# A change to a kernel

A Trainium2 kernel in raw Bass. Each change is traced through the code before it is run; then its result is given, and at the end why.

## The inputs

From the reference program:

~~~python
kernel_name = 'mk_perceiver_d1_seqx_r2_412ca3'
~~~

The reference program's inputs, by name, type and shape:

~~~text
x: float32 [16, 64, 512]
ctx_1024: float32 [16, 512, 512]
mask_BxS2_bf1: bool [16, 512]
L0_xattn_g_x: float32 [512]
L0_xattn_b_x: float32 [512]
L0_xattn_g_l: float32 [512]
L0_xattn_b_l: float32 [512]
L0_xattn_w_q: float32 [512, 512]
L0_xattn_w_kv: float32 [512, 1024]
L0_xattn_w_out: float32 [512, 512]
L0_xattn_g_o: float32 [512]
L0_xattn_b_o: float32 [512]
L0_attn_Wq: float32 [512, 512]
L0_attn_Wk: float32 [512, 512]
L0_attn_Wv: float32 [512, 512]
L0_attn_Wo: float32 [512, 512]
L0_attn_lambda_q1: float32 [32]
L0_attn_lambda_k1: float32 [32]
L0_attn_lambda_q2: float32 [32]
L0_attn_lambda_k2: float32 [32]
L0_attn_ln_w: float32 [64]
L0_attn_ln_b: float32 [64]
L0_ffn_w_gate: float32 [1408, 512]
L0_ffn_w_up: float32 [1408, 512]
L0_ffn_w_down: float32 [512, 1408]
~~~

## The kernel

This version passes the check below. Parts that the changes do not touch are left out, as marked.

~~~python
import math
from contextlib import ExitStack
import numpy as np
import concourse.bass as bass
from concourse import mybir
F32 = mybir.dt.float32
F32R = mybir.dt.float32r
BF16 = mybir.dt.bfloat16
U8 = mybir.dt.uint8
U16 = mybir.dt.uint16
U32 = mybir.dt.uint32
ALU = mybir.AluOpType
ACT = mybir.ActivationFunctionType
AX = mybir.AxisListType
P = 128
NB, LQ, S, D = 16, 64, 512, 512
# ... lines 17 to 19 left out
C = D // P
CS = S // P
# ... lines 22 to 25 left out
HALF = 512
# ... lines 27 to 37 left out
HEAD_ROWS = (slice(0, 64), slice(64, 128))
# ... lines 39 to 42 left out
QK_BUFFERS = 2 * C
# ... lines 44 to 58 left out
        self.engine, self.passed = engine, {}
    def wait_ge(self, sem, value):
        if value > self.passed.get(id(sem), 0):
            self.engine.wait_ge(sem, value)
            self.passed[id(sem)] = value
class Ring:
    def __init__(self, banks, uses, took):
        self.banks, self.uses, self.took, self.at = banks, uses, took, 0
    def take(self, unit):
        bank = self.banks[self.at % len(self.banks)]
        self.at += 1
        self.uses[bank] += 1
        self.took[unit] = (bank, self.uses[bank])
# ... lines 72 to 87 left out
        for slot in range(8):
# ... lines 89 to 119 left out
def perceiver(nc, a, out):
    ctx = ExitStack()
    with ctx:
        def sem(name):
            return ctx.enter_context(nc.semaphore(name))
        def sems(name, n):
            return [sem(f"{name}{i}") for i in range(n)]
        def sb(scope, name, shape, dt=F32):
            return scope.enter_context(nc.sbuf_tensor("sb_" + name, shape, dt))
        psum = ctx.enter_context(nc.psum_tensor("ps_banks", [P, 8, 512], F32))
# ... lines 130 to 151 left out
        cols = sb(ctx, "cols", [P, 4, C])
# ... lines 153 to 182 left out
        ln_hi, ln_lo = [None] * 2, [None] * 2
# ... lines 184 to 189 left out
        ln_t = [sb(stage_a, f"a_lnT{i}", [P, HALF]) for i in range(2)]
# ... lines 191 to 196 left out
        shift_l = sb(stage_a, "a_shift_l", [P, C])
# ... lines 198 to 207 left out
        q_pack = [sb(stage_b, f"qpack{i}", [P, C, 2, P], F32R) for i in range(2)]
        vl_pack = [sb(stage_b, f"vlpack{i}", [P, D]) for i in range(2)]
        probs = [sb(stage_b, f"probs{i}", [P, S + LQ]) for i in range(2)]
        p_t = [sb(stage_b, f"probsT{i}", [P, CS + 1, P]) for i in range(2)]
# ... lines 212 to 246 left out
        e_sb = [sb(stage_d, f"e_sb{i}", [P, 2 * H, LQ]) for i in range(2)]
# ... lines 248 to 303 left out
        filled, drained = sems("filled", 8), sems("drained", 8)
        consts_landed, row_consts_landed = sem("consts_landed"), sem("row_consts_landed")
        x_landed = sems("x_landed", 5)
        wq_landed = sems("wq_landed", C)
# ... lines 308 to 311 left out
        ln_hi_done, ln_lo_done = sem("ln_hi_done"), sem("ln_lo_done")
# ... lines 313 to 315 left out
        qk_spilled, last_keys_spilled = sems("qk_spilled", QK_BUFFERS), sem("last_keys_spilled")
        vl_spilled = sems("vl_spilled", 2)
        mask_landed, pack_landed = sems("mask_landed", 2), sems("pack_landed", 2)
# ... lines 319 to 321 left out
        shift_l_ready, gb_scaled, gb_hi_split, gb_lo_split = (
            sem(n) for n in ("shift_l_ready", "gb_scaled", "gb_hi_split", "gb_lo_split"))
        ones_set, bq_summed = sem("ones_set"), sem("bq_summed")
        mean_spilled, shift_v_landed = (sem(n) for n in ("mean_spilled", "shift_v_landed"))
        mean_landed = sems("mean_landed", 2)
        w_folded, wz_hi_split, wz_lo_split = sem("w_folded"), sem("wz_hi_split"), sem("wz_lo_split")
        w_out_hi_split, w_out_lo_split = sem("w_out_hi_split"), sem("w_out_lo_split")
        w_in_landed, w_spilled = sems("w_in_landed", 2), sem("w_spilled")
        b_zeroed, p_zeroed, q_zeroed = sem("b_zeroed"), sem("p_zeroed"), sems("q_zeroed", 2)
        lam_exped, lam_ready, lnw_ready = (sem(n) for n in ("lam_exped", "lam_ready", "lnw_ready"))
        lam_dots = sem("lam_dots")
        z_hi_done, z_split = sem("z_hi_done"), sem("z_split")
        k_hi_done, k_split = sem("k_hi_done"), sem("k_split")
        scored, s_maxed, exped, row_inverted, p_normed, mask_ready = (
            sem(n) for n in ("scored", "s_maxed", "exped", "row_inverted", "p_normed", "mask_ready"))
# ... lines 337 to 339 left out
        x_again_landed = sems("x_again_landed", 2)
        w_quantised, wt_hi_done = sem("w_quantised"), sem("wt_hi_done")
        sign_w, sign_z, sign_h = ((sem(f"signed_{n}"), sem(f"sign_used_{n}")) for n in "wzh")
        d_w_landed = sems("d_w_landed", 4)
        y_normed, y_hi_done = sem("y_normed"), sem("y_hi_done")
        d_w_hi_done, d_w_lo_done = sem("d_w_hi_done"), sem("d_w_lo_done")
        by_cos_done, roped = sems("by_cos_done", 2), sems("roped", 2)
        d_scored, d_maxed, d_exped, a_ready = sem("d_scored"), sem("d_maxed"), sem("d_exped"), sem("a_ready")
        o_sq_summed, o_scaled, t_half_done = sem("o_sq_summed"), sem("o_scaled"), sem("t_half_done")
        wgu_landed, wdn_landed = sems("wgu_landed", NP), sem("wdn_landed")
# ... lines 350 to 354 left out
        uses, took = [0] * 8, {}
        WIDE = S + LQ
        s_space = [psum[:, j:j + 2, 0:WIDE // 2] for j in range(2)]
        def o_space(r, n):
            return psum[r, 3, n * LQ:(n + 1) * LQ]
        def keys(b):
            return slice(0, WIDE) if b % 2 == 0 else slice(LQ, LQ + WIDE)
        def latent_keys(b):
            return slice(0, LQ) if b % 2 == 0 else slice(LQ + S, 2 * LQ + S)
        context_keys = slice(LQ, LQ + S)
        def chunk(b, k):
            at = LQ * (b % 2 == 0)
            if k == CS:
                return slice(0, LQ) if at else slice(S, WIDE)
            return slice(at + k * P, at + (k + 1) * P)
        def joint(m):
            return (0, slice(0, PIECES[0][1])) if m == 0 else (0, slice(PIECES[0][1], JOINT)) if m == 1 else (1, slice(0, D))
        block = ctx.enter_context(nc.Block())
        @block.tensor
        def tensor_program(e):
            on = Once(e)
            ring, ring_a = Ring([4, 5, 6, 7], uses, took), Ring(list(range(8)), uses, took)
            def claim(unit, banks=None):
                bank, nth = (banks or ring).take(unit)
                if nth > 1:
                    on.wait_ge(drained[bank], nth - 1)
                return bank
            def transposes(bank, sources):
                for k, s in enumerate(sources):
                    m = e.transpose(psum[:, bank, k * P:(k + 1) * P], s, ident[:, :])
                return m
            def turn_latents(half, c):
                on.wait_ge(consts_landed, 32)
                on.wait_ge(x_normed, 4 * (half + 1))
                bank = claim(("lnT", half, c), ring_a)
# ... lines 390 to 394 left out
            def turn_first_latents():
                on.wait_ge(consts_landed, 32)
                banks = [claim(("lnT", 0, c), ring_a) for c in range(C)]
                for k in range(4):
                    on.wait_ge(x_normed, k + 1)
                    for c, bank in enumerate(banks):
                        m = e.transpose(psum[:, bank, k * P:(k + 1) * P], x_in[:, k, c * P:(c + 1) * P], ident[:, :])
                        if k == 3:
                            m.then_inc(filled[bank])
# ... lines 404 to 410 stand in the diff
                    for n, bank in enumerate(banks):
                        cs = slice(n * P, (n + 1) * P)
                        for i, (w, x) in enumerate(((wq_hi, ln_hi), (wq_hi, ln_lo), (wq_lo, ln_hi))):
# ... lines 414 to 419 stand in the diff
                m.then_inc(filled[shift_bank])
            def query(half, n):
                cs = slice(n * P, (n + 1) * P)
                on.wait_ge(ln_lo_done, C * (half + 1))
                bank = claim(("q", half, n), ring_a)
                mm3(e, psum[:, bank, :], lambda c: (wq_hi[:, c, cs], wq_lo[:, c, cs]),
                    lambda c: (ln_hi[half][:, c, :], ln_lo[half][:, c, :]), range(C)).then_inc(filled[bank])
            def latent_key(half, n):
                cs = slice(n * P, (n + 1) * P)
                on.wait_ge(ln_lo_done, C * (half + 1))
                on.wait_ge(w_lo_split, 1)
                bank = claim(("kl", half, n), ring_a)
                mm3(e, psum[:, bank, :], lambda c: (wkv_hi[:, c, cs], wkv_lo[:, c, cs]),
                    lambda c: (ln_hi[half][:, c, :], ln_lo[half][:, c, :]), range(C)).then_inc(filled[bank])
            def latent_value(half, k):
                ts = slice(k * P, (k + 1) * P)
                on.wait_ge(ln_lo_done, C * (half + 1))
                on.wait_ge(w_lo_split, 2)
                bank = claim(("vl", half, k), ring if half else ring_a)
                mm3(e, psum[:, bank, :], lambda c: (ln_hi[half][:, c, ts], ln_lo[half][:, c, ts]),
                    lambda c: (wkv_hi[:, c, D:2 * D], wkv_lo[:, c, D:2 * D]), range(C)).then_inc(filled[bank])
            def weight_means(part):
# ... lines 442 to 444 left out
                bank = claim(("gw", part), ring_a)
                mm3(e, psum[0:2, bank, :], lambda c: (gb_hi[:, :, c], gb_lo[:, :, c]),
                    lambda c: (wkv_hi[:, c, cs], wkv_lo[:, c, cs]), range(C)).then_inc(filled[bank])
            def project_k(b, n):
# ... lines 449 to 451 left out
                bank = claim(("k", b, n))
                mm3(e, psum[:, bank, :], lambda c: (wkv_hi[:, c, cs], wkv_lo[:, c, cs]),
                    lambda c: (z_hi[i][:, c, :], z_lo[i][:, c, :]), range(C)).then_inc(filled[bank])
            def project_v(b, k):
                i, ts = b % 2, slice(k * P, (k + 1) * P)
                on.wait_ge(wz_lo_split, 2 * C)
                bank = claim(("v", b, k))
                mm3(e, psum[:, bank, :], lambda c: (z_hi[i][:, c, ts], z_lo[i][:, c, ts]),
                    lambda c: (wkv_hi[:, c, D:2 * D], wkv_lo[:, c, D:2 * D]), range(C)).then_inc(filled[bank])
            def scores(b, n):
                i, j, idx = b % 2, n % 2, C * b + n
                q = (q_pack[i][:, n, 0, :], q_pack[i][:, n, 1, :])
                on.wait_ge(k_split, C * b + n + 1)
                on.wait_ge(q_zeroed[i], 2)
# ... lines 466 to 473 left out
            def transpose_p(b, n):
                j, idx = n % 2, C * b + n
                on.wait_ge(p_normed, idx + 1)
                bank = claim(("p", b, n))
                transposes(bank, [probs[j][:, chunk(b, k)] for k in range(CS)]).then_inc(filled[bank])
                bank = claim(("pt", b, n))
                e.transpose(psum[0:LQ, bank, 0:P], probs[j][:, chunk(b, CS)], ident[:, :]).then_inc(filled[bank])
            def weigh_v(b, n):
# ... lines 482 to 487 left out
                for k in (CS, *range(CS)):
                    if k < CS:
                        on.wait_ge(drained[took["v", b, k][0]], took["v", b, k][1])
                    for h, r in enumerate(HEAD_ROWS):
                        vs = slice((2 * n + h) * DH, (2 * n + h + 1) * DH)
                        value = vl_pack[i][:, vs] if k == CS else v_sb[i][:, k, vs]
                        m = e.matmul(o_space(r, n), value, p_t[j][:, k, r], start=k == CS, stop=k == CS - 1)
                m.then_inc(v_weighed)
            def turn_weight(job):
                k = JOBS[job][4] // P
                on.wait_ge(w_quantised, job + 1)
                bank = claim(("w", job))
                transposes(bank, [w_q4[:, m * P:(m + 1) * P] for m in range(k)]).then_inc(filled[bank])
            def project_out(t):
                on.wait_ge(tile_lo_done, t + 1)
                on.wait_ge(w_out_lo_split, C)
                bank = claim(("y", t))
                mm3(e, psum[:, bank, :], lambda c: (tile_hi[:, c, :], tile_lo[:, c, :]),
                    lambda c: (w_out_hi[:, c, :], w_out_lo[:, c, :]), range(C)).then_inc(filled[bank])
            def turn_y(t):
                on.wait_ge(y_normed, t + 1)
                bank = claim(("yT", t))
                transposes(bank, [y[t % 2][:, c * P:(c + 1) * P] for c in range(C)]).then_inc(filled[bank])
            def project(t, which):
# ... lines 512 to 514 left out
                bank = claim(("dp", t, which))
                mm3(e, psum[:, bank, :], lambda c: (y_hi[t % 2][:, c, :], y_lo[t % 2][:, c, :]),
                    lambda c: (w_d_hi[which][:, c, :], w_d_lo[which][:, c, :]), range(C)).then_inc(filled[bank])
            def turn_qk(t, which):
                on.wait_ge(roped[which], t + 1)
                bank = claim(("qkT", t, which))
                transposes(bank, [by_cos[which][:, c * P:(c + 1) * P] for c in range(C)]).then_inc(filled[bank])
            def score(t):
# ... lines 523 to 528 left out
                for n in range(C):
                    for bb in range(2):
                        tok = slice(bb * LQ, (bb + 1) * LQ)
                        for j in range(4):
                            r, h, g = slice(DD * j, DD * (j + 1)), j // 2, 2 * n + bb
                            m = e.matmul(psum[LQ * h:LQ * (h + 1), j % 2, g * LQ:(g + 1) * LQ],
                                         qk_t[t % 2][r, 0, n, tok], qk_t[t % 2][r, 1, n, tok], start=True, stop=True)
                m.then_inc(d_scored)
            def turn_a(t):
                on.wait_ge(a_ready, t + 1)
                bank = claim(("aT", t))
                transposes(bank, [a_row[:, n * P:(n + 1) * P] for n in range(C)]).then_inc(filled[bank])
            def apply_v(t):
# ... lines 542 to 544 left out
                bank = claim(("ov", t))
                for n in range(C):
                    for h, q in enumerate(HEAD_ROWS):
                        hs = slice((2 * n + h) * DH, (2 * n + h + 1) * DH)
                        for r in HEAD_ROWS:
                            m = e.matmul(psum[r, bank, hs], a_t[t % 2][r, n, q], v_d[t % 3][r, hs], start=True, stop=True)
                m.then_inc(filled[bank])
            def turn_out(t):
                on.wait_ge(o_scaled, t + 1)
                bank = claim(("oT", t))
                transposes(bank, [o_raw[:, c * P:(c + 1) * P] for c in range(C)]).then_inc(filled[bank])
            def project_o(t):
                on.wait_ge(d_w_landed[3], 16)
                bank = claim(("o_out", t))
# ... lines 559 to 599 left out
            def turn_front(t):
                on.wait_ge(zq_done, t + 1)
                bank = claim(("z2", t))
                transposes(bank, [zq[t % 2][:, c * P:(c + 1) * P] for c in range(C)]).then_inc(filled[bank])
            def gate_up(t, m):
                i, (c0, w) = t % 2, PIECES[m]
                for g in range(2):
                    on.wait_ge(drained[took["z2", t][0]], took["z2", t][1])
                    on.wait_ge(wgu_landed[m], 64 * (PIECES[m][1] // P))
                    bank = claim(("gu", t, m, g))
                    mm3(e, psum[:, bank, 0:w], lambda c: (z2_hi[i][:, c, :], z2_lo[i][:, c, :]),
                        lambda c: (wgu[m][g][0][:, c, :], wgu[m][g][1][:, c, :]), range(C)).then_inc(filled[bank])
            def turn_h(t, m):
                j, cs = joint(m)
                on.wait_ge(h_quantised, 2 * t + j + 1)
                bank = claim(("hT", t, m))
                transposes(bank, [hid_q[j][:, i:i + P] for i in range(cs.start, cs.stop, P)]).then_inc(filled[bank])
            def down(t, pieces):
                if 0 in pieces:
                    on.wait_ge(wdn_landed, 32 * C)
                    claim(("dn", t))
# ... lines 621 to 628 left out
                        dot = e.matmul(psum[:, bank, :], h_lo[:, c, :], wdn[0][:, c, :], start=False, stop=last)
                if NP - 1 in pieces:
                    dot.then_inc(filled[bank])
# ... lines 632 to 638 stand in the diff
                turn_latents(1, c)
            for k in range(4):
# ... lines 641 to 644 left out
            for n in range(C):
                latent_key(1, n)
# ... lines 647 to 677 left out
            for r, _ in enumerate(steps, 8):
# ... lines 679 to 713 left out
        def vector_program(e):
            on = Once(e)
            rstds = Tally(ve_ready)
            def taken(unit):
                bank, nth = took[unit]
                on.wait_ge(filled[bank], nth)
                return bank
            def small_stats(src, i, st):
                e.bn_stats(st[0][:, i, :], src).then_inc(dve_chain.up())
            def finish_stats(first, n, st):
# ... lines 724 to 728 left out
                e.tensor_scalar(ve[:, first:first + n], mv[:, first:first + n, 1], EPS_LN, None, ALU.add).then_inc(rstds.up())
                return rstds.value
            def normal(src, dst, i, st, nth, done):
                on.wait_ge(rstd_ready, nth)
                e.tensor_scalar(dst, src, st[1][:, i, 0:1], st[3][:, i:i + 1], ALU.subtract, ALU.mult).then_inc(done)
            def x_row(half, i):
                return x_in[:, 4 * half + i, :]
            def latent_stats(half, first, n):
# ... lines 737 to 744 left out
                e.tensor_scalar(ve[:, first:first + n], mv[:, first:first + n, 1], 1.0 + EPS_LN, EPS_LN * EPS_LN,
                                ALU.mult, ALU.add).then_inc(rstds.up())
                return rstds.value
            def norm_latents(half, first, n, nth):
                for i in range(first, first + n):
                    normal(x_row(half, i), x_row(half, i), i, small_a[half], nth, x_normed)
# ... lines 751 to 756 stand in the diff
                bank, nth = took["q", half, n]
                stage = qk_stage[staged(0, n)]
                on.wait_ge(q_hi_done, C * half + n + 1)
                e.scalar_tensor_tensor(out=stage[:, :, 1, :], in0=blocks(psum[:, bank, :], LQ), scalar=shift_q[:, n:n + 1],
                                       in1=stage[:, :, 0, :].bitcast(F32), op0=ALU.add, op1=ALU.subtract).then_inc(drained[bank])
            def lo_of_latent_key(half, n):
                bank, nth = took["kl", half, n]
                stage = qk_stage[staged(1, n)]
                split_lo(blocks(psum[:, bank, :], LQ), stage[:, :, 0, :], stage[:, :, 1, :], kl_hi_done, C * half + n + 1, drained[bank])
# ... lines 766 to 770 left out
            def scale_k(b, n):
# ... lines 772 to 776 left out
                e.tensor_tensor(k_full[n % 2][:, :], psum[:, bank, :], rstd_row[:, :], ALU.mult).then_inc(drained[bank])
            def lo_of_k(b, n):
                split_lo(k_full[n % 2][:, :], k_hi[:, n, context_keys], k_lo[:, n, context_keys], k_hi_done, C * b + n + 1, k_split)
            def batch_stats(b):
                stats, mv, ve, rstd = small_b
                on.wait_ge(ctx_landed, 16 * (b + 1))
                for i in range(CS + 1):
# ... lines 784 to 786 left out
                    if i < CS:
# ... lines 788 to 793 left out
                e.tensor_scalar(ve[:, :], mv[:, :, 1], EPS_LN, None, ALU.add).then_inc(b_ve_ready)
                yield
            def fold_weight(part, c):
# ... lines 797 to 799 left out
                e.scalar_tensor_tensor(out=wkv_raw[:, c, cs], in0=wkv_raw[:, c, cs], scalar=cols[:, 0, c:c + 1],
                                       in1=mean_all[:, cs], op0=ALU.mult, op1=ALU.subtract).then_inc(w_folded)
# ... lines 802 to 804 left out
            def lo_of_w_out(c):
                split_lo(w_out_raw[:, c, :], w_out_hi[:, c, :], w_out_lo[:, c, :], w_out_hi_split, c + 1, w_out_lo_split)
            def mask_row(b):
                on.wait_ge(mask_landed[b % 2], 16 * (b // 2 + 1))
                on.wait_ge(s_maxed, C * b)
                on.wait_ge(b_zeroed, 1)
                e.tensor_scalar(mask_bias[:, context_keys], mask_in[b % 2][:, :], -1.0, F32_MAX, ALU.add, ALU.mult).then_inc(mask_ready)
            def largest(b, n):
# ... lines 813 to 818 left out
                e.tensor_tensor_reduce(blocks(probs[j][:, :], WIDE // 2), s_space[j], blocks(mask_bias[:, keys(b)], WIDE // 2),
                                       -1.0, F32_MAX, ALU.add, ALU.min, neg_max[:, n:n + 1]).then_inc(s_maxed)
# ... lines 821 to 835 left out
            def out_scale(t, nth):
# ... lines 837 to 839 left out
                e.tensor_tensor(y_row[:, :], y_row[:, :], g_o[:, :], ALU.mult).then_inc(y_scaled)
            def out_add(t):
                on.wait_ge(y_shifted, t + 1)
                on.wait_ge(x_again_landed[t % 2], 16 * (t // 2 + 1))
                e.tensor_tensor(x3[:, t, :], x3[:, t, :], y_row[:, :], ALU.add).then_inc(x2_ready)
# ... lines 845 to 848 left out
            def quantise(x, q, n, st, sign, nth, done):
                signed, sign_used = sign
                nb = n // QB
                amax, scale, inv = (st[i][:, 0:nb] for i in range(3))
# ... lines 853 to 859 left out
                e.tensor_scalar(scale, amax, SIXTH, 1e-12, ALU.mult, ALU.max).then_inc(dve_chain.up())
# ... lines 861 to 863 left out
                e.reciprocal(inv, scale).then_inc(dve_chain.up())
# ... lines 865 to 867 left out
                e.scalar_tensor_tensor(out=blocks(xn, QB), in0=blocks(x, QB), scalar=BELOW_ONE,
                                       in1=over(inv, QB), op0=ALU.mult, op1=ALU.mult).then_inc(dve_chain.up())
# ... lines 870 to 876 left out
                e.tensor_scalar(big, mag, float(0x3F80), float(0x20), ALU.max, ALU.add).then_inc(dve_chain.up())
                rounded = dve_chain.value
                yield
                e.tensor_scalar(small, small, 1.0, 64.0, ALU.min, ALU.add).then_inc(dve_chain.up())
# ... lines 881 to 887 left out
                e.scalar_tensor_tensor(out=bigf, in0=small, scalar=-65.0, in1=bigf, op0=ALU.add, op1=ALU.add).then_inc(dve_chain.up())
# ... lines 889 to 892 left out
                e.tensor_tensor(bigf, bigf, sgn, ALU.mult).then_inc(sign_used)
                yield
                on.wait_ge(sign_used, nth)
                e.tensor_tensor(blocks(q, QB), blocks(bigf, QB), over(scale, QB), ALU.mult).then_inc(done)
# ... lines 897 to 928 left out
            def rope(t, which):
# ... lines 930 to 942 left out
                for to in range(2):
                    e.tensor_tensor(turned[:, :, :, to], ps[:, :, :, 1 - to],
                                    table[:, :, to].unsqueeze(1).to_broadcast([P, 2 * H, DD // 2]), ALU.mult).then_inc(dve_chain.up())
                e.tensor_tensor(blocks(by_cos[which][:, :], DD), blocks(psum[:, bank, :], DD),
                                cosin[:, 0:1, :].to_broadcast([P, 2 * H, DD]), ALU.mult).then_inc(drained[bank])
            def soften(t):
# ... lines 949 to 957 left out
                e.tensor_tensor(e_sb[i][:, :, :], s_ps, over(mx16[i][:, :], LQ), ALU.subtract).then_inc(d_maxed)
            def combine(t):
# ... lines 960 to 962 left out
                e.tensor_reduce(sm[:, :], es[:, :, :], AX.X, ALU.add).then_inc(dve_chain.up())
# ... lines 964 to 967 left out
                e.tensor_scalar(sm[:, H:2 * H], sm[:, H:2 * H], lam[:, 5:6], None, ALU.mult).then_inc(dve_chain.up())
                on.wait_ge(dve_chain.sem, dve_chain.value)
                e.tensor_tensor(es[:, :, :], es[:, :, :], over(sm[:, :], LQ), ALU.mult).then_inc(dve_chain.up())
# ... lines 971 to 974 left out
                e.tensor_tensor(blocks(a_row[:, :], LQ), es[:, 0:H, :], es[:, H:2 * H, :], ALU.subtract).then_inc(a_ready)
            def rms(t):
# ... lines 977 to 979 left out
                e.tensor_reduce(ms[:, 0, :], blocks(o_sq[:, :], DH), AX.X, ALU.add).then_inc(o_sq_summed)
                on.wait_ge(o_sq_summed, t + 1)
                e.tensor_scalar(ms[:, 0, :], ms[:, 0, :], 1.0 / DH, EPS_RMS, ALU.mult, ALU.add).then_inc(rstds.up())
                ms_nth[t] = rstds.value
            ms_nth = {}
            def scale_out(t):
                on.wait_ge(rstd_ready, ms_nth[t])
                e.tensor_tensor(blocks(o_raw[:, :], DH), blocks(o_raw[:, :], DH), over(ms8[t % 2][:, 1, :], DH), ALU.mult).then_inc(o_scaled)
            def add(t):
                bank = taken(("o_out", t))
                e.tensor_tensor(x3[:, t, :], psum[:, bank, :], x3[:, t, :], ALU.add).then_inc(drained[bank])
            def attention():
                for k in range(A_TILES):
                    new, mid, old = k < NT, 1 <= k < NT + 1, k >= 2
                    if k >= 3:
                        add(k - 3)
# ... lines 996 to 1019 left out
                    if k == A_TILES - 1:
                        add(k - 2)
# ... lines 1022 to 1043 left out
            def hidden(t, m):
# ... lines 1045 to 1052 left out
                e.tensor_tensor(hid[j][:, cs], psum[:, bank, 0:w], gate[:, 0:w], ALU.mult).then_inc(drained[bank])
# ... lines 1054 to 1070 left out
            def close(t):
                bank = taken(("dn", t))
                e.tensor_tensor(x3[:, t, :], psum[:, bank, :], x3[:, t, :], ALU.add).then_inc(drained[bank])
            def lam_products():
                on.wait_ge(row_consts_landed, 128)
                for k in range(2):
                    e.tensor_tensor_reduce(lams[:, 2 * k, :], lams[:, 2 * k, :], lams[:, 2 * k + 1, :], 1.0, 0.0, ALU.mult, ALU.add,
                                           lam[:, k:k + 1]).then_inc(lam_dots)
            def lam_difference():
                on.wait_ge(lam_exped, 1)
                e.tensor_tensor(lam[:, 4:5], lam[:, 2:3], lam[:, 3:4], ALU.subtract).then_inc(dve_chain.up())
                on.wait_ge(dve_chain.sem, dve_chain.value)
                e.tensor_scalar(lam[:, 5:6], lam[:, 4:5], LAMBDA_INIT, None, ALU.add).then_inc(lam_ready)
                e.tensor_scalar(lnwb[:, :], lnwb[:, :], 1.0 - LAMBDA_INIT, None, ALU.mult).then_inc(lnw_ready)
            def zero_pack(i):
                for h, r in enumerate(HEAD_ROWS):
                    e.memset(q_pack[i][r, :, :, HEAD_ROWS[1 - h]].bitcast(U32), 0).then_inc(q_zeroed[i])
                e.memset(vl_pack[i][LQ:P, :], 0.0).then_inc(b_zeroed)
            def lo_of_w_q(c):
                on.wait_ge(wq_hi_split, c + 1)
                e.scalar_tensor_tensor(out=wq_lo[:, c, :], in0=w_raw[:, c, :], scalar=DH ** -0.5,
                                       in1=wq_hi[:, c, :].bitcast(F32), op0=ALU.mult, op1=ALU.subtract).then_inc(wq_lo_split)
            e.memset(half_pow[:, :], -0.5).then_inc(pow_set)
            nth = [latent_stats(0, first, 2) for first in (0, 2)]
            norm_latents(0, 0, 2, nth[0])
# ... lines 1096 to 1102 stand in the diff
            bank = taken(("qs",))
            e.tensor_scalar(shift_q[:, :], psum[:, bank, 0:C], DH ** -0.5, None, ALU.mult).then_inc(drained[bank])
            on.wait_ge(drained[bank], took["qs",][1])
# ... lines 1106 to 1111 left out
            for n in range(C):
                lo_of_latents(1, n)
            on.wait_ge(ln_lo_done, 2 * C)
            e.memset(mask_bias[:, :], 0.0).then_inc(b_zeroed)
# ... lines 1116 to 1124 left out
            for c in range(C):
                lo_of_folded(0, c)
            for n in range(C):
                lo_of_z(0, n)
            for i in (0, 2):
                on.wait_ge(qk_spilled[i], 32)
            zero_pack(0)
            for c in range(C):
                lo_of_folded(1, c)
            weight_steps = weights()
            turned = None
            steps = attention()
            for b in range(NB + 1):
# ... lines 1138 to 1141 left out
                for slot in range(8):
                    if b == 0 and slot == 3:
                        lam_products()
                        for i in range(QK_BUFFERS):
                            on.wait_ge(qk_spilled[i], 32 if i < C else 16)
                        on.wait_ge(last_keys_spilled, 16 * C)
                        for h in range(2):
                            on.wait_ge(vl_spilled[h], 64)
                        zero_pack(1)
                        for i in range(2):
                            e.memset(p_t[i][LQ:P, CS, :], 1.0).then_inc(p_zeroed)
                    if b == 2 and slot == 2:
                        lam_difference()
                    if cur and slot == 0:
                        mask_row(b)
                    if old and slot == 0:
# ... lines 1158 to 1176 left out
                        lo_of_k(b, slot - 1)
                    if nxt and slot >= 4:
                        lo_of_z(b + 1, slot - 4)
                    if slot < 5:
                        advance(stats, 1)
                    if b == 0 and slot >= 4:
                        lo_of_w_out(slot - 4)
                    if t_new is not None and slot == 5:
                        out_split(t_new)
                    if cur and slot < 4:
                        scale_k(b, slot)
                    if t_new is not None and slot == 7:
                        o_nth = out_stats(t_new)
                    if t_out is not None:
                        if slot == 0:
                            out_scale(t_out, o_nth)
# ... lines 1193 to 1207 left out
            for r, _ in enumerate(steps, 8):
# ... lines 1209 to 1259 left out
        def scalar_program(e):
            on = Once(e)
            def taken(unit):
                bank, nth = took[unit]
                on.wait_ge(filled[bank], nth)
                return bank
            def copy(dst, src, done):
                e.activation(dst, src, ACT.Identity).then_inc(done)
            def hi_of_latents(half, c):
# ... lines 1269 to 1277 stand in the diff
                copy(ln_hi[half][:, c, :], ln_t[buf][:, :], ln_hi_done)
            def hi_of_query(half, n):
                i = staged(0, n)
                bank = taken(("q", half, n))
                if half:
                    on.wait_ge(qk_spilled[i], 16)
                shift_bank, nth = took["qs",]
                on.wait_ge(drained[shift_bank], nth)
                e.activation(qk_stage[i][:, :, 0, :], blocks(psum[:, bank, :], LQ), ACT.Identity, bias=shift_q[:, n:n + 1]).then_inc(q_hi_done)
            def hi_of_latent_key(half, n):
                i = staged(1, n)
                bank = taken(("kl", half, n))
                if half:
                    on.wait_ge(qk_spilled[i], 16)
                copy(qk_stage[i][:, :, 0, :], blocks(psum[:, bank, :], LQ), kl_hi_done)
            def copy_latent_value(half, k):
                bank = taken(("vl", half, k))
                if half:
                    on.wait_ge(vl_spilled[0], 64)
                copy(v_stage[k][:, :], psum[:, bank, :], drained[bank])
            def hi_of_z(b, c):
# ... lines 1299 to 1303 left out
                if b >= 2:
                    taken(("v", b - 2, CS - 1))
# ... lines 1306 to 1314 left out
            def hi_of_w_out(c):
                on.wait_ge(w_out_landed, 16)
                copy(w_out_hi[:, c, :], w_out_raw[:, c, :], w_out_hi_split)
            def hi_of_w_q(c):
                on.wait_ge(wq_landed[c], 16)
                e.activation(wq_hi[:, c, :], w_raw[:, c, :], ACT.Copy, scale=DH ** -0.5).then_inc(wq_hi_split)
# ... lines 1321 to 1326 left out
            def copy_v(b, k):
# ... lines 1328 to 1331 left out
                e.activation(v_sb[b % 2][:, k, :], psum[:, bank, :], ACT.Identity, scale=rstd_b[:, b % 2, k:k + 1]).then_inc(drained[bank])
            def exponent(b, n):
# ... lines 1334 to 1337 left out
                e.activation(probs[j][:, :], probs[j][:, :], ACT.Exp, bias=neg_max[:, n:n + 1], scale=-1.0,
                             accum_out=row_sum[b % 2][:, n:n + 1]).then_inc(exped)
            def normalise_p(b, n):
                on.wait_ge(row_inverted, C * b + n + 1)
                e.activation(probs[n % 2][:, :], probs[n % 2][:, :], ACT.Copy, scale=row_inv[:, n:n + 1]).then_inc(p_normed)
            def copy_p(b, n):
# ... lines 1344 to 1347 left out
                copy(p_t[j][:, 0:CS, :].rearrange("p c n -> p (c n)"), psum[:, bank, :], drained[bank])
                bank = taken(("pt", b, n))
                copy(p_t[j][0:LQ, CS, :], psum[0:LQ, bank, 0:P], drained[bank])
            def copy_attn(b):
                tile, tok = x3[:, b // 2, :].rearrange("p (n t) -> p n t", n=C), slice(b % 2 * LQ, (b % 2 + 1) * LQ)
                on.wait_ge(v_weighed, C * (b + 1))
                copy(tile[:, :, tok], blocks(psum[:, 3, 0:C * LQ], LQ), attn_copied)
# ... lines 1355 to 1377 left out
            def hi_of_d_weight(which, c):
# ... lines 1379 to 1383 left out
                else:
                    taken(("v", NB - 1, CS - 1))
# ... lines 1386 to 1407 left out
            def exponent_d(t):
# ... lines 1409 to 1411 left out
                e.activation(rows, rows, ACT.Exp, scale=SCORE_SCALE).then_inc(d_exped)
# ... lines 1413 to 1425 left out
            def copy_out(t):
# ... lines 1427 to 1431 left out
                for half, done in enumerate((t_half_done, drained[bank])):
                    e.activation(t_t[t % 2][:, 2 * half:2 * half + 2, :].rearrange("p c n -> p (c n)"),
                                 psum[:, bank, half * D // 2:(half + 1) * D // 2], ACT.Identity,
                                 bias=lnwb[:, 1:2], scale=lnwb[:, 0:1]).then_inc(done)
# ... lines 1436 to 1535 left out
                hi_of_folded(1, c)
            steps = attention()
            for b in range(NB + 1):
                cur, old, nxt = b < NB, b >= 1, b + 1 < NB
                t_new = (b - 2) // 2 if b % 2 == 0 and b >= 2 else None
                for slot in range(8):
                    if b == 0 and slot >= 4:
                        hi_of_w_out(slot - 4)
                    if b == 1 and slot == 4:
                        on.wait_ge(lam_dots, 2)
                        e.activation(lam[:, 2:4], lam[:, 0:2], ACT.Exp).then_inc(lam_exped)
                    if old and slot == 0:
                        normalise_p(b - 1, 3)
                    if cur and slot >= 5:
# ... lines 1550 to 1567 left out
                    if t_new is not None and slot == 6:
                        copy_y(t_new)
                    if cur and slot < 4:
                        hi_of_k(b, slot)
                    if cur and slot >= 4:
                        copy_v(b, slot - 4)
                    for job, step in WEIGHTS.get((b, slot), ()):
                        if step == SPLIT_STEP:
                            hi_of_weight(job)
                    if b == NB - 1 and slot >= 4:
                        hi_of_d_weight(0, slot - 4)
                    if not cur:
# ... lines 1580 to 1587 left out
            for r, _ in enumerate(steps, 8):
# ... lines 1589 to 1630 left out
        def pool_program(e):
# ... lines 1632 to 1637 left out
            def spill_query(half, n):
# ... lines 1639 to 1641 left out
                copy_bits(e, q_spill[b0:b0 + NB // 2, :, n, :, :].rearrange("b p i k -> p b (i k)"),
                          qk_stage[i][:, :, :, :].rearrange("p b i k -> p b (i k)")).then_inc(qk_spilled[i], 16)
            def spill_latent_key(half, n):
# ... lines 1645 to 1647 left out
                copy_bits(e, klat_spill[b0:b0 + NB // 2, :, n, :, :].rearrange("b p i k -> p b (i k)"),
                          qk_stage[i][:, :, :, :].rearrange("p b i k -> p b (i k)")).then_inc(qk_spilled[i], 16)
            def spill_latent_value(half, k):
# ... lines 1651 to 1653 left out
                copy_bits(e, vlat_spill[t * P:(t + 1) * P, :], v_stage[k][:, :]).then_inc(vl_spilled[half], 16)
            def power_one(st, t):
                power(st[3][:, t:t + 1], st[2][:, t:t + 1])
            def shift_y(t):
                on.wait_ge(y_scaled, t + 1)
                e.tensor_tensor(y_row[:, :], y_row[:, :], b_o[:, :], ALU.add).then_inc(y_shifted)
# ... lines 1660 to 1666 left out
            def rope_sum(t, which):
                bank, nth = took["dp", t, which]
                on.wait_ge(drained[bank], nth)
                e.tensor_tensor(by_cos[which][:, :], by_cos[which][:, :], by_sin[:, :], ALU.add).then_inc(roped[which])
# ... lines 1671 to 1690 left out
            def power_batch(b):
                on.wait_ge(b_ve_ready, b + 1)
                if b >= 2:
                    bank, nth = took["v", b - 2, CS - 1]
                    on.wait_ge(drained[bank], nth)
                    on.wait_ge(rstd_spilled, 16 * (b - 1))
                e.tensor_tensor(rstd_b[:, b % 2, :], small_b[2][:, :], half_pow[:, 0:CS], ALU.pow).then_inc(b_rstd_ready)
# ... lines 1698 to 1700 left out
            on.wait_ge(consts_landed, 32)
            e.tensor_tensor(shift_l[:, :], cols[:, 3, :], cols[:, 1, :], ALU.subtract).then_inc(shift_l_ready)
            e.tensor_scalar(gb[:, 0, :], cols[:, 0, :], 1.0 / D, None, ALU.mult).then_inc(gb_scaled)
            e.tensor_scalar(gb[:, 1, :], cols[:, 1, :], 1.0, None, ALU.mult).then_inc(gb_scaled)
            for c in range(C):
                on.wait_ge(wq_landed[c], 16)
                if c == 0:
                    e.tensor_scalar(sum_bq[:, :], w_raw[:, 0, :], cols[:, 1, 0:1], None, ALU.mult).then_inc(pool_chain.up())
                    continue
                on.wait_ge(pool_chain.sem, pool_chain.value)
                e.tensor_scalar(term[:, :], w_raw[:, c, :], cols[:, 1, c:c + 1], None, ALU.mult).then_inc(pool_chain.up())
                on.wait_ge(pool_chain.sem, pool_chain.value)
                e.tensor_tensor(sum_bq[:, :], sum_bq[:, :], term[:, :], ALU.add).then_inc(bq_summed if c == C - 1 else pool_chain.up())
# ... lines 1714 to 1723 left out
            steps = attention()
            for b in range(NB + 1):
                t_new = (b - 2) // 2 if b % 2 == 0 and b >= 2 else None
                t_out = (b - 3) // 2 if b % 2 == 1 and b >= 3 else None
                for slot in range(8):
                    if b + 1 < NB and slot == 4:
                        power_batch(b + 1)
                    for job, step in WEIGHTS.get((b, slot), ()):
                        if step == SPLIT_STEP:
                            spill_weight(job)
# ... lines 1734 to 1743 left out
            for r, _ in enumerate(steps, 8):
# ... lines 1745 to 1762 left out
        def sync_program(e):
            on = Once(e)
            def taken(unit):
                bank, nth = took[unit]
                on.wait_ge(filled[bank], nth)
            def rows(name):
                return a[name].rearrange("(c p) n -> p c n", p=P)
            def load_rows(b):
                if b:
                    on.wait_ge(b_ve_ready, b)
                else:
                    taken(("lnT", 1, C - 1))
                copy_bits(e, ctx_in[:, :, :], a["ctx"][b].rearrange("(p s) d -> p s d", p=P)).then_inc(ctx_landed, 16)
            def load_columns(b):
                if b:
                    on.wait_ge(z_split, C * b)
                else:
                    taken(("lnT", 1, C - 1))
# ... lines 1781 to 1796 left out
            def spread_means(part):
                cs = slice(part * D, (part + 1) * D)
                on.wait_ge(mean_spilled, 16 * (part + 1))
                copy_bits(e, mean_all[:, cs], mean_spill[0, cs].partition_broadcast(P)).then_inc(mean_landed[part], 16)
            def load_shift_v(i):
                on.wait_ge(mean_spilled, 32)
                on.wait_ge(b_zeroed, 2 + i)
                copy_bits(e, vl_pack[i][LQ:LQ + 1, :], mean_spill[1:2, D:2 * D]).then_inc(shift_v_landed, 16)
            def load_mask(b):
                on.wait_ge(ln_lo_done, 2 * C)
                if b >= 2:
                    on.wait_ge(mask_ready, b - 1)
                copy_bits(e, mask_in[b % 2][:, :], a["mask"][b].partition_broadcast(P)).then_inc(mask_landed[b % 2], 16)
            def load_pack(b):
# ... lines 1811 to 1813 left out
                for r in HEAD_ROWS:
                    copy_bits(e, q_pack[i][r, :, :, r], q_spill[b, r]).then_inc(pack_landed[i], 16)
                for part, k in enumerate((k_hi, k_lo)):
                    copy_bits(e, k[:, :, latent_keys(b)], klat_spill[b][:, :, part, :]).then_inc(pack_landed[i], 16)
                copy_bits(e, vl_pack[i][0:LQ, :], vlat_spill[b * LQ:(b + 1) * LQ, :]).then_inc(pack_landed[i], 16)
            def load_weight(job):
                kind, g, r, c0, width = JOBS[job]
                src = a[("w_gate", "w_up")[g]][r * P:(r + 1) * P, :] if kind == "gu" else a["w_down"][r * P:(r + 1) * P, c0:c0 + width]
                on.wait_ge(p_zeroed, 2)
# ... lines 1823 to 1832 left out
            copy_bits(e, ident[:, :], a["ident"]).then_inc(consts_landed, 16)
            copy_bits(e, cols[:, :, :], a["cols"]).then_inc(consts_landed, 16)
# ... lines 1835 to 1849 left out
            for k, n in enumerate(("lq1", "lk1", "lq2", "lk2")):
# ... lines 1851 to 1857 left out
            for i in range(QK_BUFFERS):
                on.wait_ge(qk_spilled[i], 32 if i < C else 16)
            on.wait_ge(vl_spilled[0], 64)
            load_pack(0)
            load_shift_v(0)
            for n in range(C):
# ... lines 1864 to 1866 left out
                copy_bits(e, klat_spill[NB // 2:NB, :, n, :, :].rearrange("b p i k -> p b (i k)"),
                          qk_stage[i][:, :, :, :].rearrange("p b i k -> p b (i k)")).then_inc(last_keys_spilled, 16)
            for k in range(4):
                bank, nth = took["vl", 1, k]
                on.wait_ge(drained[bank], nth)
                copy_bits(e, vlat_spill[(4 + k) * P:(5 + k) * P, :], v_stage[k][:, :]).then_inc(vl_spilled[1], 16)
            for b in range(NB + 1):
# ... lines 1874 to 1877 left out
                if b == NB - 1:
                    taken(("v", NB - 2, CS - 1))
# ... lines 1880 to 1974 left out
~~~

## The check

Each version is built for the chip and then run in the instruction-level simulator with its race detector on. The run must end, and the outputs must be finite and agree with the reference within bounds. A version can fail by a data race, a semaphore race, a deadlock, NaN or inf, wrong values, a read of memory that it has not written, or a refusal by the build. The simulator fills memory that was never written with NaN and refuses most reads of bytes that still belong to an earlier tile.

## Change 1, to the kernel above

~~~diff
--- before.py
+++ after.py
@@ -404,7 +404,6 @@
                 warm_up(STAY_WARM)
             def first_queries():
                 banks = [claim(("q", 0, n), ring_a) for n in range(C)]
-                shift_bank = claim(("qs",), ring_a)
                 for c in range(C):
                     on.wait_ge(wq_lo_split, c + 1)
                     on.wait_ge(ln_lo_done, c + 1)
@@ -414,6 +413,8 @@
                             m = e.matmul(psum[:, bank, :], w[:, c, cs], x[0][:, c, :], start=c == 0 and i == 0, stop=c == C - 1 and i == 2)
                         if c == C - 1:
                             m.then_inc(filled[bank])
+            def query_shift():
+                shift_bank = claim(("qs",), ring_a)
                 on.wait_ge(bq_summed, 1)
                 for n in range(C):
                     m = e.matmul(psum[:, shift_bank, n:n + 1], sum_bq[:, n * P:(n + 1) * P], ones[:, 0:1], start=True, stop=True)
@@ -632,7 +633,9 @@
             warm_up(WARM_UP)
             turn_first_latents()
             first_queries()
-            for n in range(C):
+            latent_key(0, 0)
+            query_shift()
+            for n in range(1, C):
                 latent_key(0, n)
             weight_means(0)
             for c in range(C):
@@ -751,6 +754,14 @@
             def split_lo(full, hi, lo, hi_sem, hi_value, done):
                 on.wait_ge(hi_sem, hi_value)
                 e.tensor_tensor(lo, full, hi.bitcast(F32), ALU.subtract).then_inc(done)
+            def first_latents(c):
+                bank = taken(("lnT", 0, c))
+                on.wait_ge(consts_landed, 32)
+                on.wait_ge(shift_l_ready, 1)
+                e.tensor_scalar(ln_t[c % 2][:, :], psum[:, bank, :], cols[:, 2, c:c + 1], shift_l[:, c:c + 1],
+                                ALU.mult, ALU.add).then_inc(drained[bank])
+                on.wait_ge(drained[bank], took["lnT", 0, c][1])
+                lo_of_latents(0, c)
             def lo_of_latents(half, c):
                 split_lo(ln_t[c % 2][:, :], ln_hi[half][:, c, :], ln_lo[half][:, c, :], ln_hi_done, C * half + c + 1, ln_lo_done)
             def lo_of_query(half, n):
@@ -1096,7 +1107,7 @@
             norm_latents(0, 2, 2, nth[1])
             for c in range(C):
                 lo_of_w_q(c)
-                lo_of_latents(0, c)
+                first_latents(c)
             nth = latent_stats(1, 0, 4)
             split_lo(gb[:, :, :], gb_hi[:, :, :], gb_lo[:, :, :], gb_hi_split, 1, gb_lo_split)
             split_lo(wkv_raw[:, :, 0:D], wkv_hi[:, :, 0:D], wkv_lo[:, :, 0:D], w_hi_split, 1, w_lo_split)
@@ -1269,9 +1280,12 @@
                 buf = c % 2
                 bank = taken(("lnT", half, c))
                 on.wait_ge(consts_landed, 32)
-                if C * half + c >= 2:
-                    on.wait_ge(ln_lo_done, C * half + c - 1)
                 on.wait_ge(shift_l_ready, 1)
+                if half == 0:
+                    e.activation(ln_hi[0][:, c, :], psum[:, bank, :], ACT.Identity,
+                                 bias=shift_l[:, c:c + 1], scale=cols[:, 2, c:c + 1]).then_inc(ln_hi_done)
+                    return
+                on.wait_ge(ln_lo_done, C + c - 1)
                 e.activation(ln_t[buf][:, :], psum[:, bank, :], ACT.Identity,
                              bias=shift_l[:, c:c + 1], scale=cols[:, 2, c:c + 1]).then_inc(drained[bank])
                 on.wait_ge(drained[bank], took["lnT", half, c][1])
~~~

### Trace

1. The diff, hunk by hunk.
- Hunk 1: `shift_bank = claim(("qs",), ring_a)` leaves `first_queries`; touches the order of `ring_a`, `took`, `uses`.
- Hunk 2: new `query_shift` holds that claim, the `bq_summed` wait and the shift matmuls.
- Hunk 3: TensorE order becomes `first_queries`, `latent_key(0, 0)`, `query_shift`, `latent_key(0, 1..3)`.
- Hunk 4: new VectorE `first_latents(c)`: reads `psum[:, bank, :]` of `("lnT", 0, c)`, writes `ln_t[c % 2]`, increments `drained[bank]`, then calls `lo_of_latents(0, c)`.
- Hunk 5: the VectorE loop calls `first_latents(c)` in place of `lo_of_latents(0, c)`.
- Hunk 6: ScalarE for half 0 reads the same bank, writes `ln_hi[0][:, c, :]` directly, increments `ln_hi_done` and returns; half 1 waits for `ln_lo_done >= C + c - 1`.

2. Bank numbers. C = 512 // 128 = 4. `ring_a` runs over banks 0 to 7. The body of `warm_up` is left out, so the numbers assume it takes no bank from `ring_a`.
- `turn_first_latents`: `("lnT", 0, 0..3)` get banks 0 to 3, use 1.
- `first_queries`: `("q", 0, 0..3)` get banks 4 to 7, use 1.
- Before the change: `qs` bank 0 use 2, `kl,0,0` bank 1 use 2, `kl,0,1` bank 2, `kl,0,2` bank 3, `kl,0,3` bank 4 use 2.
- After the change: `kl,0,0` bank 0 use 2, `qs` bank 1 use 2, the rest unchanged.
The number of claims is the same, and consumers look banks up through `took`, so later ring positions do not move.

3. The readers of bank c for `("lnT", 0, c)`. TensorE increments `filled[bank]` on the transpose with `k == 3`.
ScalarE, `hi_of_latents(0, c)`, waits before its PSUM read:
- `taken(("lnT", 0, c))`, which is `filled[c] >= 1`;
- `consts_landed >= 32`;
- `shift_l_ready >= 1`.
VectorE, `first_latents(c)`, waits before its PSUM read:
- `wq_hi_split >= c + 1` from `lo_of_w_q(c)`;
- `filled[c] >= 1`, `consts_landed >= 32`, `shift_l_ready >= 1`;
- from the previous trip, `drained[c-1] >= 1` and `ln_hi_done >= c`.
Before the change only ScalarE read this bank. Now both engines read all 128 partitions and all 512 columns of it.

4. Does anything order the two reads? The ScalarE read of bank c raises `ln_hi_done` to c + 1. VectorE waits for `ln_hi_done >= C * half + c + 1` only inside `lo_of_latents(0, c)`, which stands after the `tensor_scalar`.
- c = 0: VectorE has waited for no `ln_hi_done` value before reading bank 0.
- c = 1: it has waited for 1, which covers the ScalarE read of bank 0, not bank 1.
- c = 3: it has waited for 3, which covers banks 0 to 2.
In the other direction, ScalarE returns for half 0 with no wait on `drained[bank]` or `ln_lo_done`.
One indirect edge remains: `wq_hi_split >= c + 1` comes from ScalarE's `hi_of_w_q(c)`. It would order the reads if `hi_of_w_q(c)` stood after `hi_of_latents(0, c)` in the ScalarE program. That call order lies in the lines left out (1436 to 1535). On the printed lines, no edge joins the two reads.

5. Is a read against a read a fault? The Trainium skill, page "PSUM — Partial Sum Buffer", states that any two different engines on one bank and 32-partition quadrant at once raise a collision error, ScalarE read with VectorE read included, and that colliding readers mostly get wrong data. Both operands are `psum[:, bank, :]`, so all four quadrants overlap. Both engines are released by the same increment of `filled[c]`. This is a PSUM bank conflict between unordered accesses, first at c = 0.

6. Reuse of banks 0 to 3 by TensorE. `claim` waits for `drained[bank] >= nth - 1 = 1`, now incremented by VectorE's `tensor_scalar`, which says nothing about ScalarE's read. Can `latent_key(0, 0)` overwrite bank 0 under that read? It waits `ln_lo_done >= C * (half + 1) = 4`. The fourth increment comes from `lo_of_latents(0, 3)` after `ln_hi_done >= 4`, so all four ScalarE reads have completed. `first_queries` already passed the same value at c = 3, which also covers `query_shift` on bank 1. The write-after-read closes.

7. Semaphore counts.
- `drained[0..3]`: one increment for use 1, moved from ScalarE to VectorE; total unchanged.
- `ln_hi_done`: four increments for half 0, all from ScalarE as before; half 1 continues at 5 to 8, matching `C * half + c + 1`.
- `ln_lo_done`: untouched, four per half.
VectorE's wait `drained[bank] >= 1` can be met only by its own instruction, since the second increment needs TensorE's refill.

8. The buffer `ln_t`. For half 0, VectorE alone writes and reads it. The read-after-write is covered by `on.wait_ge(drained[bank], took["lnT", 0, c][1])`. The write at c = 2 to `ln_t[0]` follows the read at c = 0 on the same engine with no wait on `ln_lo_done >= 1`; likewise c = 3 against c = 1. Two semaphore waits on later VectorE instructions of trip c = 1 lie between: `drained[1] >= 1` is the completion of the `tensor_scalar` issued after that read. Whether this counts as completion of the earlier instruction is not settled here; it is a possible fault, later than step 5.
For half 1, ScalarE waits `ln_lo_done >= 4 + c - 1`: 3 at c = 0, covering the read of `ln_t[0]` at (0, 2), and with it the VectorE write; 4 at c = 1, covering (0, 3); 6 at c = 3. These equal the old values.

9. Deadlock from the reordering? `latent_key(0, 0)` needs `w_lo_split >= 1` from VectorE's `split_lo(wkv_raw[:, :, 0:D], ...)`, which stands before `taken(("qs",))`, so VectorE supplies it without the shift. That split needs `w_hi_split >= 1` from ScalarE; its place relative to `hi_of_query`, which waits on the drained shift bank, is left out. `query_shift` needs `drained[1] >= 1` from `first_latents(1)` and `bq_summed` from GpSimd, neither depending on `kl,0,0` in the printed lines. No printed cycle forms.

10. Operands and values. The new `tensor_scalar` has one PSUM tensor input and two fp32 pointer scalars of one dtype, `cols[:, 2, c:c + 1]` and `shift_l[:, c:c + 1]`, written by the DMA behind `consts_landed` and by GpSimd behind `shift_l_ready`. Both waits are present. The low part is VectorE's full value minus ScalarE's high part, so hi + lo reproduces VectorE's value; a rounding difference between the engines is absorbed in the low part.

11. Weighing. Counts, bank reuse and operands close. The unordered ScalarE and VectorE reads of one PSUM bank in steps 3 to 5 stand on every trip of the first loop and are met before anything else; the same-engine overwrite of `ln_t` ranks second. The forecast is a data race in the form of a PSUM bank conflict on the bank of `("lnT", 0, 0)`, unless the unprinted ScalarE call order supplies the edge through `wq_hi_split`.

Verdict before the run: it fails with a data race (chance of passing: 17 in 100).

### Result

The version failed with a data race.

~~~text
PsumBankConflict: PSUM bank conflict (core 0): DVE READ(ps_banks) and the earlier Activation READ(ps_banks) both use PSUM bank 0, partitions 0-31, and nothing orders them: the earlier instruction is Activation instruction #7 and engine DVE is only synchronized with Activation instructions through #5.
Prior Instruction I-9624 : ACT Activation wait:S[shift_l_ready]>=1 out=[dt.float32r@sb_a_lnT_hi0_set:[[2048, 128], [1, 512]]] in=[dt.float32@ps_banks_set:[[4096, 128], [1, 512]], dt.float32@sb_a_shift_l_set:[[4, 128], [1, 1]], dt.float32@sb_cols_set+8:[[16, 128], [1, 1]], 0] func=ActivationFunctionType.Identity  update:S[ln_hi_done]++1
Current Instruction I-6289 : DVE TensorScalarPtr wait:S[shift_l_ready]>=1 out=[dt.float32@sb_a_lnT0_set:[[512, 128], [1, 512]]] in=[dt.float32@ps_banks_set:[[4096, 128], [1, 512]], dt.float32@sb_cols_set+8:[[16, 128], [1, 1]], dt.float32@sb_a_shift_l_set:[[4, 128], [1, 1]]] op0=AluOpType.mult reverse0=False op1=AluOpType.add reverse1=False apply_transpose=False is_tensor_scalar_addr=False is_scalar_tensor_tensor=False is_tensor_tensor_scan=False negate_second_output=False  update:S[drained0]++1
~~~

## Trying a fix

Step 4 found it. The Activation READ of `PSUM bank 0`, instruction #7, raises `ln_hi_done`. The DVE `TensorScalarPtr` in `first_latents(0)` is synchronized only through Activation #5. A repair must bring the `ln_hi_done` wait ahead of each `tensor_scalar`, for every c.

~~~diff
--- before.py
+++ after.py
@@ -757,4 +757,5 @@
             def first_latents(c):
                 bank = taken(("lnT", 0, c))
+                on.wait_ge(ln_hi_done, c + 1)
                 on.wait_ge(consts_landed, 32)
                 on.wait_ge(shift_l_ready, 1)
~~~

`ln_hi_done >= c + 1` counts ScalarE's read of bank c, so VectorE reads afterwards and `drained[bank]` covers both reads. ScalarE's half 0 waits on nothing `first_latents` raises, so no printed cycle forms. The moved shift adds no cycle either: `w_hi_split` already had to precede VectorE's drain of it. Remaining risk: the `ln_t` reuse at c = 2, where `drained[1] >= 1` completes a later VectorE instruction than the read, and faults hidden in left-out lines. Chance of passing: 87 in 100.

The patched version passed the check.

The run confirms the cause and bears out that no further fault shows in the simulator; the patched version was not run on a chip. The patch cures the fault and keeps every hunk of the change, giving up only the overlap of the two reads of one bank. "A repair must bring the `ln_hi_done` wait ahead" is too strong: ScalarE could instead wait for VectorE's `drained[bank]` before its read, provided that `hi_of_w_q(c)` stands before `hi_of_latents(0, c)` in the left-out ScalarE order; otherwise VectorE's `wq_hi_split` wait would close a cycle.

## Why change 1 failed

The rule that decides the case comes from the Trainium skill, page "PSUM — Partial Sum Buffer": two engines must not access one bank and 32-partition quadrant at once, reads against reads included.

In the original kernel ScalarE was the only reader of this bank while it held `("lnT", 0, 0)`. VectorE took `ln_t` from SBUF, after `ln_hi_done`.

A chip would be harmed wherever the reads overlap: that page reports an error status and mostly wrong data for colliding readers (not run on a chip).

The trace in hindsight. Steps 4 and 5 decided it.

Step 8 miscounts: "Two semaphore waits on later VectorE instructions". Between the read of `ln_t[0]` at c = 0 and its rewrite at c = 2, one printed wait is met by a VectorE instruction, `drained[1] >= 1`.

Steps 2, 4 and 9 rested on left-out lines. The message confirms bank 0 and settles step 4's doubt: no edge through `wq_hi_split` orders the read. Step 8's second suspicion, VectorE rewriting `ln_t`, is not borne out: the patched version keeps that reuse with no added `ln_lo_done` wait, and it passes. Step 9's doubt closes on printed lines. Before the change, VectorE already waited for `w_hi_split` ahead of draining the shift bank, and `hi_of_query` waited for that drain.

To carry over. When a change makes ScalarE and VectorE both access one PSUM bank and quadrant, check that a semaphore wait, direct or through a chain of waits, makes one access complete before the other begins. Two reads of the same bank and quadrant conflict just as a write does.
